# Rescheduling the lead-in: bias transposes, warm-up matmuls, and the first weight Gram block with its diagonal

A Trainium2 kernel in raw Bass, reviewed for correctness before it was run.

## The reference

~~~python
import numpy as np
import jax
import jax.numpy as jnp
def _softmax(x, axis=-1):
    return jax.nn.softmax(x, axis=axis)
def _gelu(x):
    return jax.nn.gelu(x, approximate=True)
def _silu(x):
    return jax.nn.silu(x)
def _sigmoid(x):
    return jax.nn.sigmoid(x)
def _layernorm(x, axis=-1, eps=1e-05):
    m = jnp.mean(x, axis=axis, keepdims=True)
    v = jnp.var(x, axis=axis, keepdims=True)
    return (x - m) / jnp.sqrt(v + eps)
def _scatter_add(tgt, idx, src, axis=0):
    return tgt.at[idx].add(src)
def _segment_sum(src, seg, n):
    return jax.ops.segment_sum(src, seg, n)
kernel_name = 'mk_xattn_seq_d1_seqx_r2_432b35'
def setup_inputs(seed: int=0):
    np.random.seed(seed)
    _w = jnp.asarray
    def _rec_inputs():
        import jax
        import jax.numpy as jnp
        _rk = jax.random.key(seed)
        x = -0.0005207 + 1.001 * jax.random.normal(jax.random.fold_in(_rk, 1), (16, 256, 512), jnp.float32)
        _lenS = 256 - jax.random.randint(jax.random.fold_in(_rk, 7), (16,), 0, max(1, 256 // 4) + 1, jnp.int32)
        _lenS2 = 256 - jax.random.randint(jax.random.fold_in(_rk, 8), (16,), 0, max(1, 256 // 4) + 1, jnp.int32)
        _ctx_1024P = jax.random.normal(jax.random.fold_in(_rk, 11), (16, 16, 512), jnp.float32)
        _ctx_1024c = jax.random.dirichlet(jax.random.fold_in(_rk, 511), 0.3 * jnp.ones((16,), jnp.float32), (16, 256))
        _ctx_1024t = jnp.einsum('bsk,bkd->bsd', _ctx_1024c, _ctx_1024P)
        _ctx_1024t = _ctx_1024t * jax.lax.rsqrt(jnp.mean(jnp.square(_ctx_1024t)) + 1e-12) * 0.953939
        ctx_1024 = 4.13588e-05 + 0.999923 * (_ctx_1024t + 0.3 * jax.random.normal(jax.random.fold_in(_rk, 611), (16, 256, 512), jnp.float32))
        fside_BxSx2_0 = jax.random.uniform(jax.random.fold_in(_rk, 13), (16, 256, 2), jnp.float32, 0.0, 0.999707)
        fside_BxS2x2_0 = jax.random.uniform(jax.random.fold_in(_rk, 14), (16, 256, 2), jnp.float32, 0.0, 0.999884)
        _validS = jnp.arange(256)[None, :] < _lenS[:, None]
        _validS2 = jnp.arange(256)[None, :] < _lenS2[:, None]
        _causal = jnp.tril(jnp.ones((256, 256), dtype=bool))
        mask_BxS2_bf1 = jnp.ones((16, 256), dtype=bool)
        return (x, ctx_1024, fside_BxSx2_0, fside_BxS2x2_0, mask_BxS2_bf1)
    x, ctx_1024, fside_BxSx2_0, fside_BxS2x2_0, mask_BxS2_bf1 = _rec_inputs()
    def _L0_xattn_setup():
        import jax, jax.numpy as jnp
        import numpy as np
        LN_EPS = 1e-05
        def _ln(x, g, b):
            mu = jnp.mean(x, axis=-1, keepdims=True)
            var = jnp.var(x, axis=-1, keepdims=True)
            return (x - mu) * jax.lax.rsqrt(var + LN_EPS) * g + b
        key = jax.random.key(seed)
        ks = jax.random.split(key, 16)
        B, L, T, D, H = (4, 256, 1024, 512, 16)
        Dh = D * 4
        s = 0.02
        return {'queries': jax.random.normal(ks[0], (B, L, D), jnp.float32), 'tokens': jax.random.normal(ks[1], (B, T, D), jnp.float32), 'token_mask': jnp.ones((B, T), jnp.bool_), 'query_coords': jax.random.uniform(ks[2], (B, L, 2), jnp.float32), 'token_coords': jax.random.uniform(ks[3], (B, T, 2), jnp.float32), 'q_norm_g': jnp.ones((D,), jnp.float32), 'q_norm_b': jnp.zeros((D,), jnp.float32), 'kv_norm_g': jnp.ones((D,), jnp.float32), 'kv_norm_b': jnp.zeros((D,), jnp.float32), 'in_proj_w': jax.random.normal(ks[4], (3 * D, D), jnp.float32) * s, 'in_proj_b': jnp.zeros((3 * D,), jnp.float32), 'out_proj_w': jax.random.normal(ks[5], (D, D), jnp.float32) * s, 'out_proj_b': jnp.zeros((D,), jnp.float32), 'spatial_scale': jnp.ones((H,), jnp.float32), 'spatial_offset': jnp.zeros((H,), jnp.float32), 'mlp_norm_g': jnp.ones((D,), jnp.float32), 'mlp_norm_b': jnp.zeros((D,), jnp.float32), 'mlp_w1': jax.random.normal(ks[6], (Dh, D), jnp.float32) * s, 'mlp_b1': jnp.zeros((Dh,), jnp.float32), 'mlp_w2': jax.random.normal(ks[7], (D, Dh), jnp.float32) * s, 'mlp_b2': jnp.zeros((D,), jnp.float32)}
    _L0_xattn_all = _L0_xattn_setup()
    _L0_xattn_in = {k: v for k, v in _L0_xattn_all.items() if k in ('q_norm_g', 'q_norm_b', 'kv_norm_g', 'kv_norm_b', 'in_proj_w', 'in_proj_b', 'out_proj_w', 'out_proj_b', 'spatial_scale', 'spatial_offset', 'mlp_norm_g', 'mlp_norm_b', 'mlp_w1', 'mlp_b1', 'mlp_w2', 'mlp_b2')}
    del _L0_xattn_all
    return {'x': x, 'ctx_1024': ctx_1024, 'fside_BxSx2_0': fside_BxSx2_0, 'fside_BxS2x2_0': fside_BxS2x2_0, 'mask_BxS2_bf1': mask_BxS2_bf1, 'L0_xattn_q_norm_g': _L0_xattn_in['q_norm_g'], 'L0_xattn_q_norm_b': _L0_xattn_in['q_norm_b'], 'L0_xattn_kv_norm_g': _L0_xattn_in['kv_norm_g'], 'L0_xattn_kv_norm_b': _L0_xattn_in['kv_norm_b'], 'L0_xattn_in_proj_w': _L0_xattn_in['in_proj_w'], 'L0_xattn_in_proj_b': _L0_xattn_in['in_proj_b'], 'L0_xattn_out_proj_w': _L0_xattn_in['out_proj_w'], 'L0_xattn_out_proj_b': _L0_xattn_in['out_proj_b'], 'L0_xattn_spatial_scale': _L0_xattn_in['spatial_scale'], 'L0_xattn_spatial_offset': _L0_xattn_in['spatial_offset'], 'L0_xattn_mlp_norm_g': _L0_xattn_in['mlp_norm_g'], 'L0_xattn_mlp_norm_b': _L0_xattn_in['mlp_norm_b'], 'L0_xattn_mlp_w1': _L0_xattn_in['mlp_w1'], 'L0_xattn_mlp_b1': _L0_xattn_in['mlp_b1'], 'L0_xattn_mlp_w2': _L0_xattn_in['mlp_w2'], 'L0_xattn_mlp_b2': _L0_xattn_in['mlp_b2']}
def reference(x, ctx_1024, fside_BxSx2_0, fside_BxS2x2_0, mask_BxS2_bf1, L0_xattn_q_norm_g, L0_xattn_q_norm_b, L0_xattn_kv_norm_g, L0_xattn_kv_norm_b, L0_xattn_in_proj_w, L0_xattn_in_proj_b, L0_xattn_out_proj_w, L0_xattn_out_proj_b, L0_xattn_spatial_scale, L0_xattn_spatial_offset, L0_xattn_mlp_norm_g, L0_xattn_mlp_norm_b, L0_xattn_mlp_w1, L0_xattn_mlp_b1, L0_xattn_mlp_w2, L0_xattn_mlp_b2):
    import jax
    import jax.numpy as jnp
    def _L0_xattn_ref(queries, tokens, token_mask, query_coords, token_coords, q_norm_g, q_norm_b, kv_norm_g, kv_norm_b, in_proj_w, in_proj_b, out_proj_w, out_proj_b, spatial_scale, spatial_offset, mlp_norm_g, mlp_norm_b, mlp_w1, mlp_b1, mlp_w2, mlp_b2):
        import jax, jax.numpy as jnp
        import numpy as np
        LN_EPS = 1e-05
        def _ln(x, g, b):
            mu = jnp.mean(x, axis=-1, keepdims=True)
            var = jnp.var(x, axis=-1, keepdims=True)
            return (x - mu) * jax.lax.rsqrt(var + LN_EPS) * g + b
        B, L, D = queries.shape
        T = tokens.shape[1]
        H = spatial_scale.shape[0]
        hd = D // H
        q = _ln(queries, q_norm_g, q_norm_b)
        kv = _ln(tokens, kv_norm_g, kv_norm_b)
        qp = q @ in_proj_w[:D].T + in_proj_b[:D]
        kp = kv @ in_proj_w[D:2 * D].T + in_proj_b[D:2 * D]
        vp = kv @ in_proj_w[2 * D:].T + in_proj_b[2 * D:]
        qh = qp.reshape(B, L, H, hd).transpose(0, 2, 1, 3)
        kh = kp.reshape(B, T, H, hd).transpose(0, 2, 1, 3)
        vh = vp.reshape(B, T, H, hd).transpose(0, 2, 1, 3)
        scores = jnp.einsum('bhld,bhtd->bhlt', qh, kh) / np.sqrt(hd).astype(np.float32)
        diff = query_coords[:, :, None, :] - token_coords[:, None, :, :]
        dist = jnp.sqrt(jnp.maximum(jnp.sum(diff * diff, axis=-1), 0.0))
        bias = -spatial_scale[None, :, None, None] * dist[:, None] + spatial_offset[None, :, None, None]
        scores = scores + bias
        key_padding = ~token_mask
        scores = jnp.where(key_padding[:, None, None, :], -jnp.inf, scores)
        attn = jax.nn.softmax(scores, axis=-1)
        attn_out = jnp.einsum('bhlt,bhtd->bhld', attn, vh)
        attn_out = attn_out.transpose(0, 2, 1, 3).reshape(B, L, D)
        attn_out = attn_out @ out_proj_w.T + out_proj_b
        x = queries + attn_out
        h = _ln(x, mlp_norm_g, mlp_norm_b)
        h = jax.nn.gelu(h @ mlp_w1.T + mlp_b1, approximate=False)
        x = x + (h @ mlp_w2.T + mlp_b2)
        return x
    x = _L0_xattn_ref(x, ctx_1024, mask_BxS2_bf1, fside_BxSx2_0, fside_BxS2x2_0, L0_xattn_q_norm_g, L0_xattn_q_norm_b, L0_xattn_kv_norm_g, L0_xattn_kv_norm_b, L0_xattn_in_proj_w, L0_xattn_in_proj_b, L0_xattn_out_proj_w, L0_xattn_out_proj_b, L0_xattn_spatial_scale, L0_xattn_spatial_offset, L0_xattn_mlp_norm_g, L0_xattn_mlp_norm_b, L0_xattn_mlp_w1, L0_xattn_mlp_b1, L0_xattn_mlp_w2, L0_xattn_mlp_b2)
    return x
_drawn_inputs = setup_inputs
def setup_inputs(seed=0):
    import zlib
    import numpy as np
    out = dict(_drawn_inputs(seed))
    spreads = {'L0_xattn_q_norm_g': (1.0, 0.6),
     'L0_xattn_q_norm_b': (0.0, 2.0),
     'L0_xattn_kv_norm_g': (1.0, 0.6),
     'L0_xattn_kv_norm_b': (0.0, 0.42),
     'L0_xattn_in_proj_b': (0.0, 0.1),
     'L0_xattn_out_proj_b': (0.0, 0.1),
     'L0_xattn_spatial_scale': (1.0, 0.6),
     'L0_xattn_spatial_offset': (0.0, 2.0),
     'L0_xattn_mlp_norm_g': (1.0, 0.2),
     'L0_xattn_mlp_norm_b': (0.0, 0.348),
     'L0_xattn_mlp_b1': (0.0, 0.1),
     'L0_xattn_mlp_b2': (0.0, 0.1)}
    factors = {'fside_BxSx2_0': 8.0, 'fside_BxS2x2_0': 8.0}
    for name, (base, spread) in spreads.items():
        noise = np.random.default_rng([zlib.crc32(name.encode()), seed]).standard_normal(out[name].shape)
        drawn = base * np.exp(spread * noise) if base else spread * noise
        out[name] = jnp.asarray(drawn.astype(out[name].dtype))
    for name, factor in factors.items():
        out[name] = (out[name] * factor).astype(out[name].dtype)
    return out
~~~

## The kernel before

This version passed the check below.

Parts that the change does not touch are left out, as marked.

~~~python
import itertools
from contextlib import ExitStack
import concourse.bass as bass
from concourse import mybir
F32 = mybir.dt.float32
F16 = mybir.dt.float16
BF16 = mybir.dt.bfloat16
U8 = mybir.dt.uint8
ALU = mybir.AluOpType
ACT = mybir.ActivationFunctionType
AX = mybir.AxisListType
P = 128
LN_EPS = 1e-05
TINY = 1e-20
HI, LO = 0, 1
PASSES = ((HI, HI), (HI, LO), (LO, HI))
W_SCALE = 2.0 ** 10
W_SCALE_WIDE = 2.0 ** 14
A_SCALE = 2.0 ** 10
H_SCALE = 2.0 ** 10
P_SCALE = 2.0 ** 14
class Gate:
    def __init__(self, engine):
        self.engine, self.reached = engine, {}
    def wait_ge(self, sem, value):
        if value > self.reached.get(id(sem), 0):
            self.reached[id(sem)] = value
            self.engine.wait_ge(sem, value)
def due(slot, first, every, count):
    k, rest = divmod(slot - first, every)
    return (k,) if rest == 0 and 0 <= k < count else ()
def build_block(nc, x, ctx, tok_xy, q_xy, mask, w_qkv, w_o, w_1, w_2, cols, b_o, b_2, sp_scale, sp_offset, out, w2_dram):
    B, L, D = x.shape
    T = ctx.shape[1]
    H = sp_scale.shape[1]
    HD = D // H
    FF = w_1.shape[1]
    KT = D // P
    LC, TC = L // P, T // P
    HG, HPG = H // 4, 4
    MT = FF // P
    N_ITEMS = B * H
    N_HG = B * HG
    N_TILES = B * LC
    SCORE_SCALE = float(HD) ** -0.5
    assert (B, L, T, D, HD, KT, HG, MT) == (16, 256, 256, 512, 32, 4, 4, 16)
    es = ExitStack()
    with es:
        ARENA, ARENA_END = 16512, 229344
# ... lines 50 to 61 left out
        CH, XT_RING, C_STAGES = 4, 3, 3
# ... lines 63 to 135 left out
        def bank(name):
            return es.enter_context(nc.psum_tensor(name, [P, 512], F32))
# ... lines 138 to 143 left out
        def sem(name):
            return es.enter_context(nc.semaphore(name))
        def sems(name, count):
            return [sem(f"{name}{i}") for i in range(count)]
        DMA = 16
        G_Q, B_Q, G_KV, B_KV, B_IN, G_M, B_M, B_1 = 0, 4, 8, 12, 16, 28, 32, 36
        SEC_Q, SEC_K, SEC_V, SEC_O = range(4)
        ITEM, GROUP, BATCH = 1, HPG, H
        W1, W2 = range(2)
        N_CHUNKS = MT // CH
        FIRST = 2 * H
        FIRST_HG = FIRST // HPG
        FIRST_TILES = 2 * LC
        SPLIT = N_ITEMS - FIRST
        def n_split(i):
            return i - FIRST + 1
        UP = 31
        DOWN = UP + 6
        N_STEPS = B * MT
        FIRST_SLOT, LAST_SLOT = -32, DOWN + N_STEPS + 4
# ... lines 164 to 186 left out
        ID_ONES, ID_HALF, ID_FILL, ID_STACK, ID_EYE = 1, 3, 4, 6, 8
        AT = {SEC_K: 0, SEC_Q: 1, SEC_V: 2, SEC_O: 3}
        N_W, AT_W1, AT_W2 = 12, 4, 8
        WSQ = (KT, 2 * KT, 2 * KT + 1, 2 * KT + 2)
        BIAS_K, BIAS_Q, BIAS_V, BIAS_1 = 2, 4, 5, 6
        GS = list(itertools.accumulate((2, 4, 1, 2) + (1, 1, 1, 2) + (1, 1, 1, 1)))
        GS_ALL = GS[-1] + 2
        GAINED_Q = GS[0] + 2
        TOTAL = (-30, -28, -4, -2) + tuple(range(0, 32, 4))
        NORM = (-28, -25, -3, -1) + tuple(range(1, 33, 4))
        GAIN = (-27, -24, -3, 0) + tuple(range(2, 34, 4))
# ... lines 198 to 214 left out
        GRAM = -2
        QK_PROJ = -7
        V_PROJ, O_PROJ, H_APPLY = (0, 4), (23, 25), (25, 27)
# ... lines 218 to 236 left out
        ROWS = 32 * (KT - 1) + 1
        ps_bias_1, ps_tot = ps_up[1], ps_up[0]
        MIX = {0: 0, 1: 1, 2: 0}
        BIASED = (0, 1, 2, 4, 5, 6, 7)
# ... lines 241 to 302 left out
        def sync_program(engine):
# ... lines 304 to 341 left out
            def h_turn(b, tt):
                gate.wait_ge(s_hlo, n_half(b, tt))
                gate.wait_ge(s_m1, MT * (b - 1))
                gate.wait_ge(s_wlo, n_piece(2 * N_CHUNKS - 3, KT - 1))
                e.dma_start_transpose(hT[:, b % 2, tt, :, :], h_nat[:, tt, :, :].rearrange("p w d -> p (w d)")).then_inc(s_ht[tt], DMA)
            def load_residual(t):
# ... lines 348 to 362 left out
            def load_weight(sec):
                e.dma_start(w_stage[sec][:], w_src(sec)).then_inc(s_w[sec - SEC_V], DMA)
            def load_quarters(sec):
                for k in range(KT):
                    e.dma_start(w_stage[sec][:, k, :], w_src(sec)[:, k, :]).then_inc((s_wk if sec == SEC_K else s_wq)[k], DMA)
            def load_chunk(n, half_of):
                if n >= C_STAGES:
                    gate.wait_ge(s_wlo, n_piece(n - C_STAGES, 2 * half_of + 1))
                    gate.wait_ge(s_brow, 3 + min(n - C_STAGES + 1, N_CHUNKS))
                dst = c_stage[n % C_STAGES][:, 2 * half_of:2 * half_of + 2, :]
                e.dma_start(dst, c_half(n, half_of)).then_inc(s_wc[n % C_STAGES][half_of], DMA)
            def store_w2(s):
                gate.wait_ge(s_wlo, n_piece(N_CHUNKS, s))
                e.dma_start(w2_dram[s], w2_stage(s)).then_inc(s_w2st[s % W2_RING], DMA)
            def load_small():
# ... lines 378 to 386 left out
            for slot in range(FIRST_SLOT, LAST_SLOT + 1):
                if slot == -32:
                    e.dma_start(cols_sb[:], cols).then_inc(s_cols, DMA)
                for sec, at_slot in ((SEC_K, -31), (SEC_Q, -29)):
                    if slot == at_slot:
                        load_quarters(sec)
                for sec, at_slot in ((SEC_V, -25), (SEC_O, -14)):
                    if slot == at_slot:
                        load_weight(sec)
                if slot == -28:
# ... lines 397 to 422 left out
                for tt in range(LC):
                    for b in due(slot, 18 + tt, BATCH, B):
                        load_residual(2 * b + tt)
                    for b in due(slot, DOWN + MT + 2 + tt, BATCH, B):
                        store_out(2 * b + tt)
                for step in due(slot, -6, 2 * ITEM, 2 * N_CHUNKS * 2):
                    load_chunk(*divmod(step, 2))
            for ring in range(X1_RING):
                last = (N_TILES - 1 - ring) // X1_RING
                e.wait_ge(s_store[ring], DMA * (last + 1))
        def tensor_program(engine):
            e, gate = engine, Gate(engine)
            def weight_bias(sec):
                gate.wait_ge(s_cols, DMA)
                b_ln = B_Q if sec == SEC_Q else B_KV
                if sec == SEC_V:
                    gate.wait_ge(s_row, ROW_Q)
                for k in range(KT):
                    if sec == SEC_V:
                        gate.wait_ge(s_w[0], DMA)
                    else:
                        gate.wait_ge((s_wk if sec == SEC_K else s_wq)[k], DMA)
                    for q in range(KT):
                        mm = e.matmul(ps_bias[sec][32 * q:32 * q + 1, 0:P], cols_sb[:, b_ln + k:b_ln + k + 1], w_stage[sec][:, k, q * P:(q + 1) * P],
# ... lines 447 to 452 left out
            def turn_bias_1():
                gate.wait_ge(s_row, ROW_1)
                for c in range(N_CHUNKS):
                    mm = e.transpose(bias_turned(ps_bias_1, c), rows_1[0:ROWS, c * P:(c + 1) * P], ident[0:ROWS, 0:ROWS])
                mm.then_inc(s_bturn)
# ... lines 458 to 474 left out
            def total(w):
                gate.wait_ge(s_mix, 4)
                if w >= 2:
                    gate.wait_ge(s_top, 1)
                gate.wait_ge(s_n2, w)
                if AT_W1 <= w < AT_W2:
                    gate.wait_ge(s_top, 1)
                    factors = mix_top[:].to_broadcast([P, P])
                else:
                    factors = (mix[:, MIX[w]:MIX[w] + 1] if w in MIX else one[:]).to_broadcast([P, P])
                if w in (AT[SEC_V], AT[SEC_O]):
                    gate.wait_ge(s_wsq, WSQ[w])
                    squares = sums[:, of_tensor(w)]
                elif w < AT_W1:
                    gate.wait_ge(s_wsq, WSQ[w])
                    squares = w_ssq[:, w, :]
                else:
                    gate.wait_ge(s_wh, w - AT_W1 + 1)
                    squares = ssq[:, w - AT_W1:w - AT_W1 + 1]
                parts = squares.shape[-1]
                for k in range(parts):
                    mm = e.matmul(ps_tot[:, of_tensor(w)], factors, squares[:, k:k + 1], start=(k == 0), stop=(k == parts - 1))
                mm.then_inc(s_tot)
            def mix_spread():
                gate.wait_ge(s_mix, 4)
                gate.wait_ge(s_id, ID_EYE)
                gate.wait_ge(s_n2, 2)
                e.matmul(spread_of, mix[:, 2:3].to_broadcast([P, P]), ident[:], start=True, stop=True).then_inc(s_spread)
            def gram(n):
                for half_of in range(2):
                    gate.wait_ge(s_wc[n % C_STAGES][half_of], n_staged(n))
                gate.wait_ge(s_top, 1)
                gate.wait_ge(s_n2, AT_W1 - 1 + n)
                gate.wait_ge(s_wh, n)
                for k in range(KT):
                    rows = upper_halves(n, k)
                    for q in range(KT):
                        block = rows[:, q * P:(q + 1) * P]
                        mm = e.matmul(gram_of, block, block, start=(k == 0 and q == 0), stop=(k == KT - 1 and q == KT - 1))
                mm.then_inc(s_gram)
            def qk_project():
                for G in range(N_HG):
                    b, hg = divmod(G, HG)
                    for which, sec in ((0, SEC_K), (1, SEC_Q)):
                        for tt in range(LC):
                            gate.wait_ge(s_xt[2 * which + tt], DMA * (b + 1))
                        gate.wait_ge(s_qklo, n_qk(G, which) - 1)
                        gate.wait_ge(s_wlo, AT[sec] + 1)
                        for k in range(KT):
                            for wp, xp in PASSES:
                                last = (k, wp, xp) == (KT - 1,) + PASSES[-1]
                                mm = e.matmul(ps_qk[:, which * L:(which + 1) * L], w_sec[sec][:, wp, k, hg * P:(hg + 1) * P],
                                              xT_of(b, which)[:, :, xp * KT + k, :], start=(k, wp, xp) == (0, 0, 0), stop=last)
                                if last:
                                    mm.then_inc(s_qk)
                                yield
            def vo_project():
                for use in vo_uses:
                    kind, b, tt = use
                    if kind == "v":
                        gate.wait_ge(s_xt[tt], DMA * (b + 1))
                        gate.wait_ge(s_wlo, AT[SEC_V] + 1)
                    else:
                        gate.wait_ge(s_alo, 4 * b + 4)
                        gate.wait_ge(s_wlo, AT[SEC_O] + 1)
                    gate.wait_ge(*vo_empty(use))
                    for k in range(KT):
                        for xp, wp in PASSES:
                            first, last = (k, xp, wp) == (0, 0, 0), (k, xp, wp) == (KT - 1,) + PASSES[-1]
                            if kind == "v":
                                mm = e.matmul(ps_vo[:], xT_of(b, 0)[:, tt, xp * KT + k, :],
                                              w_sec[SEC_V][:, wp, k, :], start=first, stop=last)
                            else:
                                mm = e.matmul(ps_vo[:], attnT[:, b % 2, xp, k, tt * P:(tt + 1) * P],
# ... lines 549 to 597 left out
            def mlp_up(s):
                b, m = divmod(s, MT)
                for tt in range(LC):
                    gate.wait_ge(s_ht[tt], DMA * (b + 1))
                gate.wait_ge(s_wlo, n_piece(N_CHUNKS - 1, KT - 1))
                gate.wait_ge(s_u, s - 1)
                gate.wait_ge(s_n2, N_W)
                gate.wait_ge(s_bcol, BIAS_1)
                for k in range(KT):
# ... lines 607 to 610 left out
            def mlp_down(s):
                b, m = divmod(s, MT)
                chunk, i = divmod(s, CH)
                gate.wait_ge(s_hidlo, chunk + 1)
                gate.wait_ge(s_w2[s % W2_RING], DMA * (s // W2_RING + 1))
                gate.wait_ge(s_whole, FIRST)
                gate.wait_ge(s_wh, 2 * N_CHUNKS)
                for tt in range(LC):
                    if m == 0:
                        gate.wait_ge(s_out, 2 * (b - 1) + tt + 1)
                    for hp, wp in PASSES:
                        mm = e.matmul(ps_down[tt][:], hid[:, chunk % HID_RING, i, hp, tt * P:(tt + 1) * P], w_2_sb[:, s % W2_RING, wp, :],
                                      start=(m == 0 and (hp, wp) == PASSES[0]), stop=(m == MT - 1 and (hp, wp) == PASSES[-1]))
                mm.then_inc(s_m2)
            def clear_rows():
                e.matmul(ps_bias_1[:], w_sec[SEC_K][:, HI, 0, 0:P], w_sec[SEC_K][:, HI, 0, :], start=True, stop=True)
            def warm(count, *banks):
                gate.wait_ge(s_id, ID_FILL)
                for n in range(count):
                    e.matmul(banks[n % len(banks)][:], fill[:, 0, 0:P], fill, start=True, stop=True)
            def keep_busy(bank, count):
                gate.wait_ge(s_wlo, AT[SEC_K] + 1)
                for _ in range(count):
                    e.matmul(bank[:], w_sec[SEC_K][:, HI, 0, 0:P], w_sec[SEC_K][:, HI, 0, :], start=True, stop=True)
            STEPS = KT * len(PASSES)
            SLOT_STEPS = 14
            VO_FILL = 6
            qk, vo, vo_ready = qk_project(), vo_project(), 0
            for slot in range(FIRST_SLOT, LAST_SLOT + 1):
                if slot == -32:
                    warm(10, ps_down[0], ps_down[1])
                    column_totals()
                for at_slot, count in ((-30, 1), (-28, 1), (-8, 12), (-6, 6)):
                    if slot == at_slot:
                        warm(count, ps_pv)
                if -1 <= slot < UP:
                    scores(slot + 1)
                for i in due(slot, 3, ITEM, FIRST):
                    turn(i)
                for sec, at_slot in ((SEC_K, -31), (SEC_Q, -29), (SEC_V, -3)):
                    if slot == at_slot:
                        weight_bias(sec)
                if slot == 0:
                    clear_rows()
                if slot == 4:
                    value_bias_out()
                for s in due(slot, UP, ITEM, N_STEPS):
                    mlp_up(s)
                for which in range(2):
                    for G in due(slot, QK_PROJ + 2 * which, GROUP, N_HG):
                        for _ in range(STEPS):
                            next(qk)
                for w in range(N_W):
                    if slot == TOTAL[w]:
                        total(w)
                if slot == -9:
                    mix_spread()
                    turn_bias(SEC_K)
                    turn_bias(SEC_Q)
                if slot == 1:
                    turn_bias(SEC_V)
                if slot == 18:
                    turn_bias_1()
                for n in due(slot, GRAM, CH, 2 * N_CHUNKS):
                    gram(n)
                for step in due(slot, 1, ITEM, MT):
                    w1_bias(*divmod(step, CH))
                for tt in range(2):
                    vo_ready += STEPS * len(due(slot, V_PROJ[tt], BATCH, B))
                    vo_ready += STEPS * len(due(slot, O_PROJ[tt], BATCH, B))
                vo_done = min(VO_FILL, vo_ready)
                for _ in range(vo_done):
                    next(vo)
                vo_ready -= vo_done
                for G in due(slot, 8, GROUP, FIRST_HG):
                    attend_whole(G)
                for G in due(slot, 9 + GROUP * FIRST_HG, GROUP, N_HG - FIRST_HG):
                    attend(FIRST_HG + G)
                for i in due(slot, UP, ITEM, N_ITEMS - 1 - UP):
                    scores(UP + 1 + i)
                if 0 <= slot < DOWN:
                    taken = 1 + (2 if due(slot, 3, ITEM, FIRST) else 0) + (5 if due(slot, 8, GROUP, FIRST_HG) else 0) + (6 if slot % 2 else 0) + (6 if slot >= UP else 0)
                    taken += vo_done + (1 if due(slot, 1, ITEM, MT) else 0) + (5 if due(slot, GRAM, CH, 2 * N_CHUNKS) else 0)
                    taken += 16 if slot == 4 else 0
                    gate.wait_ge(s_bcol, BIAS_Q)
                    gate.wait_ge(s_whole, min(slot - 3, FIRST))
                    keep_busy(ps_down[slot % 2], max(0, SLOT_STEPS - taken))
                for s in due(slot, DOWN, ITEM, N_STEPS):
                    mlp_down(s)
        def scalar_program(engine):
            e, gate = engine, Gate(engine)
            def columns_square():
                gate.wait_ge(s_cols, DMA)
                e.activation(cols_sq[:], cols_sb[:], ACT.Square).then_inc(s_colsq)
            def quarter_squares(sec):
                for k in range(KT):
                    gate.wait_ge((s_wk if sec == SEC_K else s_wq)[k], DMA)
                    gate.wait_ge(s_wsq, KT * AT[sec] - KT + k + 1)
                    e.activation(square_out[:, k * D:(k + 1) * D], w_stage[sec][:, k, :], ACT.Square,
                                 accum_out=w_ssq[:, AT[sec], k:k + 1]).then_inc(s_wsq)
            def weight_square(sec):
                w = AT[sec]
                gate.wait_ge(s_w[sec - SEC_V], DMA)
                gate.wait_ge(s_wsq, WSQ[w - 1])
                e.activation(square_out[:], w_stage[sec][:].rearrange("p k n -> p (k n)"), ACT.Square,
                             accum_out=sums[:, of_tensor(w)]).then_inc(s_wsq)
            def bias_row(sec):
                gate.wait_ge(s_brow, AT[sec] + 1)
                if sec == SEC_V:
                    gate.wait_ge(s_bturn, ROW_K)
                e.activation(row_of(sec)[0:ROWS, :], bias_rows(ps_bias[sec]), ACT.Copy).then_inc(s_row)
            def bias_rows_1():
                gate.wait_ge(s_brow, 3 + N_CHUNKS)
                gate.wait_ge(s_mkept, DMA)
                gate.wait_ge(s_colsum, 1)
                e.activation(rows_1[0:ROWS, :], ps_bias_1[0:ROWS, :], ACT.Copy).then_inc(s_row)
            def weight_hi(sec, pieces):
                gate.wait_ge(s_gs, GAINED_Q if sec == SEC_Q else GS[AT[sec]])
                for k in pieces:
                    scale = factor[:, 2:3] if sec == SEC_O else gain[:, sec, k:k + 1]
                    e.activation(w_sec[sec][:, HI, k, :], w_stage[sec][:, k, :], ACT.Copy, scale=scale).then_inc(s_whi)
            def w1_hi(c, k):
                gate.wait_ge(s_gs, GS[AT_W1 + c])
                gate.wait_ge(s_wlo, 2)
                gate.wait_ge(s_brow, 2)
                e.activation(w_1_sb[:, HI, k, c * D:(c + 1) * D], staged(c, k), ACT.Copy, scale=gain_1[:, c, k:k + 1]).then_inc(s_whi)
            def w2_hi(s):
                c, m = divmod(s, CH)
                gate.wait_ge(s_gs, GS[AT_W2 + c])
                gate.wait_ge(s_w2st[s % W2_RING], DMA * (s // W2_RING))
                e.activation(w_2_sb[:, s % W2_RING, HI, :], staged(N_CHUNKS + c, m), ACT.Copy, scale=w_2_scale[:, c:c + 1]).then_inc(s_whi)
            def v_hi(b, tt):
                gate.wait_ge(s_v, n_half(b, tt))
# ... lines 744 to 792 left out
            def up_out(s):
                chunk, i = divmod(s, CH)
                gate.wait_ge(s_m1, s + 1)
                gate.wait_ge(s_hidlo, chunk - U_RING + 1)
                gate.wait_ge(s_gs, GS[AT_W1 + 3])
                gate.wait_ge(s_bcol, BIAS_1)
                gate.wait_ge(s_wlo, n_piece(2 * N_CHUNKS - 2, KT - 1))
                e.activation(u[:, chunk % U_RING, i, :], ps_up[s % 2][:, 0:L], ACT.Identity, scale=up_scale[:, chunk % N_CHUNKS:chunk % N_CHUNKS + 1],
                             bias=bias_1[:, s % MT:s % MT + 1]).then_inc(s_u)
            def mlp_gelu(chunk):
                gate.wait_ge(s_u, CH * (chunk + 1))
                tile = u[:, chunk % U_RING, :, :]
                e.activation(tile, tile, ACT.Gelu).then_inc(s_gelu)
            for slot in range(FIRST_SLOT, LAST_SLOT + 1):
                if slot == -32:
                    columns_square()
                for k in due(slot, 2, 2, N_ITEMS // 2):
                    scaled_sums(k)
                for which in range(2):
                    for G in due(slot, QK_PROJ + 2 * which + 1, GROUP, N_HG):
                        qk_hi(G, which)
                for G in due(slot, 10, GROUP, N_HG):
                    if slot >= UP:
                        attn_hi(G)
                for i in due(slot, 4, ITEM, FIRST):
                    whole(i)
                for i in due(slot, 0, ITEM, N_ITEMS):
                    exps(i)
                for G in due(slot, 10, GROUP, N_HG):
                    if slot < UP:
                        attn_hi(G)
                for s in due(slot, UP, ITEM, N_STEPS):
                    up_out(s)
                for tt in range(TC):
                    for b in due(slot, V_PROJ[tt] + 2, BATCH, B):
                        v_hi(b, tt)
                for sec, at_slot in ((SEC_K, -26), (SEC_Q, -24), (SEC_V, 0)):
                    if slot == at_slot:
                        bias_row(sec)
                if slot == 17:
                    bias_rows_1()
                for sec, at_slot in ((SEC_K, -25), (SEC_Q, -20), (SEC_V, -3)):
                    if slot == at_slot:
                        weight_hi(sec, range(KT))
                for half_of in due(slot, 1, ITEM, 2):
                    weight_hi(SEC_O, range(2 * half_of, 2 * half_of + 2))
                for sec, at_slot in ((SEC_K, -31), (SEC_Q, -30)):
                    if slot == at_slot:
                        quarter_squares(sec)
                if slot == -6:
                    dist_sqrt(0)
                for sec, at_slot in ((SEC_V, -6), (SEC_O, -4)):
                    if slot == at_slot:
                        weight_square(sec)
                for c in range(2):
                    if slot == -22:
                        dist_square(0, c)
                    for b in after_first(slot, -1 + c, 7 + c):
                        dist_square(b, c)
                for step in due(slot, 2, ITEM, MT):
                    w1_hi(*divmod(step, KT))
                for s in due(slot, 18, ITEM, MT):
                    w2_hi(s)
                for chunk in due(slot, UP + CH - 1, CH, B * N_CHUNKS):
                    mlp_gelu(chunk)
                for b in after_first(slot, 2, 10):
                    dist_sqrt(b)
        def vector_program(engine):
# ... lines 861 to 870 left out
            def mix_largest():
                gate.wait_ge(s_spread, 1)
                e.tensor_reduce(mix_top[:], spread_of, AX.X, ALU.max).then_inc(s_top)
            def diagonal(n):
                gate.wait_ge(s_gram, n + 1)
                gate.wait_ge(s_tot, AT_W1 + n + 1)
                gate.wait_ge(s_id, ID_EYE)
                gate.wait_ge(s_bturn, ROW_Q)
# ... lines 879 to 881 left out
            def square_norm(w):
                gate.wait_ge(s_tot, w + 2)
                mine, square = norm2[:, w:w + 1], ps_tot[:, of_tensor(w)]
                if w in BIASED:
                    bias = {AT[s]: s for s in (SEC_K, SEC_Q, SEC_V)}.get(w, 5 + w - AT_W1)
                    gate.wait_ge(s_mix, 4)
                    e.tensor_scalar(mine, square, bias_d[:, bias:bias + 1], TINY, ALU.add, ALU.max).then_inc(s_n2)
                else:
                    e.tensor_scalar(mine, square, TINY, None, ALU.max).then_inc(s_n2)
            def gains(w):
                gate.wait_ge(s_pow, w + 1)
# ... lines 893 to 895 left out
                if w < AT[SEC_O]:
                    sec = {AT[s]: s for s in (SEC_K, SEC_Q, SEC_V)}[w]
                    g = G_Q if sec == SEC_Q else G_KV
                    e.tensor_scalar(gain[:, sec, :], cols_sb[:, g:g + KT], my_inv, W_SCALE, ALU.mult, ALU.mult).then_inc(s_gs)
                    if sec != SEC_V:
                        e.tensor_scalar(b_scale[:, sec:sec + 1], my_inv, A_SCALE, None, ALU.mult).then_inc(s_gs)
                elif w == AT[SEC_O]:
                    e.tensor_scalar(factor[:, 2:3], my_inv, W_SCALE_WIDE, None, ALU.mult).then_inc(s_gs)
                    e.scalar_tensor_tensor(out=factor[:, 3:4], in0=mine, scalar=1.0 / (A_SCALE * W_SCALE_WIDE),
                                           in1=norm[:, AT[SEC_V]:AT[SEC_V] + 1], op0=ALU.mult, op1=ALU.mult).then_inc(s_gs)
                elif w < AT_W2:
                    c = w - AT_W1
                    e.tensor_scalar(gain_1[:, c, :], cols_sb[:, G_M:G_M + KT], my_inv, W_SCALE_WIDE, ALU.mult, ALU.mult).then_inc(s_gs)
                    if c == N_CHUNKS - 1:
                        e.tensor_scalar(up_scale[:], norm[:, AT_W1:AT_W2], 1.0 / (H_SCALE * W_SCALE_WIDE), None, ALU.mult).then_inc(s_gs)
                else:
                    c = w - AT_W2
                    e.tensor_scalar(w_2_scale[:, c:c + 1], my_inv, W_SCALE_WIDE, None, ALU.mult).then_inc(s_gs)
            def score_factors():
                key, query = slice(AT[SEC_K], AT[SEC_K] + 1), slice(AT[SEC_Q], AT[SEC_Q] + 1)
                e.scalar_tensor_tensor(out=factor[:, 0:1], in0=norm[:, query], scalar=-SCORE_SCALE / A_SCALE ** 2,
                                       in1=norm[:, key], op0=ALU.mult, op1=ALU.mult).then_inc(s_gs)
                e.scalar_tensor_tensor(out=factor[:, 1:2], in0=inv[:, query], scalar=A_SCALE ** 2 / SCORE_SCALE,
                                       in1=inv[:, key], op0=ALU.mult, op1=ALU.mult).then_inc(s_gs)
            def hidden_norm():
                e.tensor_tensor(hid_norm[:, 0, :], norm[:, AT_W2:N_W], norm[:, AT_W1:AT_W2], ALU.mult).then_inc(s_n2)
                gate.wait_ge(s_n2, N_W + 1)
                e.tensor_tensor(hid_norm[:, 1, :], hid_norm[:, 0, :], hid_norm[:, 0, :], ALU.mult).then_inc(s_n2)
                gate.wait_ge(s_n2, N_W + 2)
                e.tensor_reduce(norm2[:, N_W:N_W + 1], hid_norm[:, 1, :], AX.X, ALU.add).then_inc(s_n2)
                gate.wait_ge(s_n2, N_W + 3)
                e.tensor_scalar(norm2[:, N_W:N_W + 1], norm2[:, N_W:N_W + 1], TINY, None, ALU.max).then_inc(s_n2)
            def hidden_scales():
                gate.wait_ge(s_pow, N_W + 1)
# ... lines 930 to 936 left out
            def small_scale():
                gate.wait_ge(s_gs, GS[AT[SEC_Q]])
                e.tensor_scalar(scale_neg[:], scale_neg[:], factor[:, 1:2], -1.0, ALU.mult, ALU.mult).then_inc(s_cst)
                e.tensor_scalar(offset_sb[:], offset_sb[:], factor[:, 1:2], None, ALU.mult).then_inc(s_cst)
            def bias_column(sec):
# ... lines 942 to 944 left out
                gate.wait_ge(s_bcol, 2 * AT[sec] + 1)
                gate.wait_ge(s_gs, GAINED_Q if sec == SEC_Q else GS[AT[sec]])
                e.tensor_scalar(bias_qkv[:, part], bias_qkv[:, part], b_scale[:, sec:sec + 1], None, ALU.mult).then_inc(s_bcol)
            def bias_v_spread():
# ... lines 949 to 971 left out
            def w1_lo(c, k):
                gate.wait_ge(s_whi, n_hi(AT_W1 + c, k))
                gate.wait_ge(s_brow, 3)
                if k >= KT // 2:
# ... lines 976 to 978 left out
            def w2_lo(s):
                c, m = divmod(s, CH)
                gate.wait_ge(s_whi, n_hi(AT_W2, s))
                e.scalar_tensor_tensor(out=w_2_sb[:, s % W2_RING, LO, :], in0=staged(N_CHUNKS + c, m), scalar=w_2_scale[:, c:c + 1],
                                       in1=w_2_sb[:, s % W2_RING, HI, :], op0=ALU.mult, op1=ALU.subtract).then_inc(s_wlo)
            def masks():
# ... lines 985 to 1015 left out
            def score_max(i):
# ... lines 1017 to 1019 left out
                gate.wait_ge(s_exp, 2 * (i - SOFT_RING) + 2)
                gate.wait_ge(s_gs, GS[AT[SEC_Q]])
                for lc in range(LC):
                    e.tensor_tensor_reduce(soft[:, ring, lc, :], ps_s[:, lc * T:(lc + 1) * T], soft[:, ring, lc, :], factor[:, 0:1],
# ... lines 1024 to 1056 left out
                e.bn_aggr(mean_var[:, 4 + tt, :], stats[:, 4 + tt, :]).then_inc(s_hag)
                gate.wait_ge(s_hag, t + 1)
                gate.wait_ge(s_hrs, t - 1)
                e.tensor_scalar(shift[:, 4 + tt:5 + tt], mean_var[:, 4 + tt, 0:1], -1.0, None, ALU.mult)
                e.tensor_scalar(var_eps[:, 4 + tt:5 + tt], mean_var[:, 4 + tt, 1:2], LN_EPS, H_SCALE ** -2, ALU.add, ALU.mult).then_inc(s_hve)
            def hid_lo(chunk):
                gate.wait_ge(s_hidhi, chunk + 1)
                e.scalar_tensor_tensor(out=hid[:, chunk % HID_RING, :, LO, :], in0=u[:, chunk % U_RING, :, :], scalar=hid_scale[:, chunk % N_CHUNKS:chunk % N_CHUNKS + 1],
                                       in1=hid[:, chunk % HID_RING, :, HI, :], op0=ALU.mult, op1=ALU.subtract).then_inc(s_hidlo)
            def mlp_out(t):
                tile = x1[:, t % X1_RING, :]
                gate.wait_ge(s_m2, MT * (t // 2 + 1))
                gate.wait_ge(s_xb2, t + 1)
                e.scalar_tensor_tensor(out=tile, in0=ps_down[t % 2][:], scalar=factor[:, 4:5], in1=tile, op0=ALU.mult, op1=ALU.add).then_inc(s_out)
            for slot in range(FIRST_SLOT, LAST_SLOT + 1):
                if slot == -31:
                    column_sums()
                for i in due(slot, 0, ITEM, N_ITEMS):
                    score_max(i)
                for k in due(slot, 2, 2, N_ITEMS // 2):
                    inverse(k)
                for b, n in at_tile(slot, (-30, -29, -17, -17), (-30, -30, -28, -28), (1, 2, 4, 4), (9, 10, 15, 15)):
                    norm_stats(b, n)
                    norm_aggregate(b, n)
                for b, which in at_pair(slot, (-29, -17), (-30, -28), (2, 4), (10, 15)):
                    norm_eps(b, which)
                if slot == -30:
                    mix_columns()
                if slot == -8:
                    mix_largest()
                for n in due(slot, GRAM + 1, CH, 2 * N_CHUNKS):
                    diagonal(n)
                for w in range(N_W):
                    if slot == NORM[w]:
                        square_norm(w)
                    if slot == GAIN[w]:
                        gains(w)
                if slot == 31:
                    hidden_norm()
                if slot == 33:
                    hidden_scales()
                if slot == -26:
                    small_negate()
                if slot == -21:
                    bias_column(SEC_K)
                if slot == -5:
                    bias_column(SEC_Q)
                    masks()
                    score_factors()
                if slot == 3:
                    bias_v_spread()
                if slot == 5:
                    bias_out()
                if slot == 21:
                    bias1_columns()
                for tt in range(LC):
                    for b in due(slot, O_PROJ[tt] + 2, BATCH, B):
                        add_residual(b, tt)
                        h_stats(b, tt)
                    for b in due(slot, DOWN + MT, BATCH, B):
                        mlp_out(2 * b + tt)
                for i in due(slot, 3 + FIRST, ITEM, SPLIT):
# ... lines 1119 to 1124 left out
                for G in due(slot, 10, GROUP, N_HG):
                    if slot >= UP:
                        attn_lo(G)
                for chunk in due(slot, UP + CH + 1, CH, B * N_CHUNKS):
                    hid_lo(chunk)
                for sec, pieces, at_slot in ((SEC_K, range(1), -26), (SEC_K, range(1, KT), -25), (SEC_Q, range(KT), -20),
                                            (SEC_V, range(KT), -3)):
                    if slot == at_slot:
                        weight_lo(sec, pieces)
                for half_of in due(slot, 1, ITEM, 2):
# ... lines 1135 to 1151 left out
        def gpsimd_program(engine):
            e, gate = engine, Gate(engine)
            def norm_root(w):
                gate.wait_ge(s_n2, w + 1 if w < N_W else N_W + 4)
                gate.wait_ge(s_id, ID_HALF)
                e.tensor_tensor(norm[:, w:w + 1], norm2[:, w:w + 1], half[:, 0, 0:1], ALU.pow).then_inc(s_pow)
# ... lines 1158 to 1183 left out
            def h_hi(b, tt):
                gate.wait_ge(s_hap, n_half(b, tt))
                gate.wait_ge(s_ht[tt], DMA * b)
                if tt == 1:
                    gate.wait_ge(s_wh, 2 * N_CHUNKS)
                e.tensor_scalar(h_nat[:, tt, HI, :], x1_n[:], 1.0, 1.0, ALU.mult, ALU.mult).then_inc(s_hhi)
            def dist_sum(b):
# ... lines 1191 to 1215 left out
            def hid_hi(chunk):
                gate.wait_ge(s_gelu, chunk + 1)
                gate.wait_ge(s_m2, CH * (chunk - HID_RING + 1))
                gate.wait_ge(s_gs, GS_ALL)
                gate.wait_ge(s_wlo, n_piece(2 * N_CHUNKS - 1, KT - 1))
                e.tensor_scalar(hid[:, chunk % HID_RING, :, HI, :], u[:, chunk % U_RING, :, :], hid_scale[:, chunk % N_CHUNKS:chunk % N_CHUNKS + 1], 1.0,
                                ALU.mult, ALU.mult).then_inc(s_hidhi)
# ... lines 1223 to 1289 left out
def kernel(**inputs):
# ... lines 1291 to 1295 left out
    B, L, D = x.shape
# ... lines 1297 to 1317 left out
    for name, v in lay.items():
        arrays[f"in_{name}"] = np.ascontiguousarray(v)
        aps.append(nc.dram_tensor(f"in_{name}", v.shape, mybir.dt.from_np(v.dtype), kind="ExternalInput").ap())
    out = nc.dram_tensor("out_0", x.shape, F32, kind="ExternalOutput").ap()
    x1 = nc.dram_tensor("x1_scratch", (B * L // P, P, D), F32).ap()
# ... lines 1323 to 1325 left out
~~~

## The change

The change re-times the prologue of a hand-synchronised attention and MLP kernel so that the engines block each other less before the main slots begin. The ScalarE copy of the key bias row moves behind the key weight split. The two bias transposes on TensorE are spread over slots -8 and -6, which lets the key projection run before the query bias is turned, and the filler matmuls at slot -8 drop from 12 to 8. The first Gram product and its diagonal each move one slot later, and every Gram product now waits for one more `square_norm`, so that the shared PSUM bank has been read before it is written again.

~~~diff
--- before.py
+++ after.py
@@ -503,9 +503,9 @@
             def gram(n):
                 for half_of in range(2):
                     gate.wait_ge(s_wc[n % C_STAGES][half_of], n_staged(n))
                 gate.wait_ge(s_top, 1)
-                gate.wait_ge(s_n2, AT_W1 - 1 + n)
+                gate.wait_ge(s_n2, AT_W1 + n)
                 gate.wait_ge(s_wh, n)
                 for k in range(KT):
                     rows = upper_halves(n, k)
                     for q in range(KT):
@@ -639,9 +639,9 @@
             for slot in range(FIRST_SLOT, LAST_SLOT + 1):
                 if slot == -32:
                     warm(10, ps_down[0], ps_down[1])
                     column_totals()
-                for at_slot, count in ((-30, 1), (-28, 1), (-8, 12), (-6, 6)):
+                for at_slot, count in ((-30, 1), (-28, 1), (-8, 8), (-6, 6)):
                     if slot == at_slot:
                         warm(count, ps_pv)
                 if -1 <= slot < UP:
                     scores(slot + 1)
@@ -664,16 +664,20 @@
                     if slot == TOTAL[w]:
                         total(w)
                 if slot == -9:
                     mix_spread()
+                if slot == -8:
                     turn_bias(SEC_K)
+                if slot == -6:
                     turn_bias(SEC_Q)
                 if slot == 1:
                     turn_bias(SEC_V)
                 if slot == 18:
                     turn_bias_1()
-                for n in due(slot, GRAM, CH, 2 * N_CHUNKS):
-                    gram(n)
+                if slot == GRAM + 1:
+                    gram(0)
+                for n in due(slot, GRAM + CH, CH, 2 * N_CHUNKS - 1):
+                    gram(n + 1)
                 for step in due(slot, 1, ITEM, MT):
                     w1_bias(*divmod(step, CH))
                 for tt in range(2):
                     vo_ready += STEPS * len(due(slot, V_PROJ[tt], BATCH, B))
@@ -825,9 +829,9 @@
                     up_out(s)
                 for tt in range(TC):
                     for b in due(slot, V_PROJ[tt] + 2, BATCH, B):
                         v_hi(b, tt)
-                for sec, at_slot in ((SEC_K, -26), (SEC_Q, -24), (SEC_V, 0)):
+                for sec, at_slot in ((SEC_K, -24), (SEC_Q, -24), (SEC_V, 0)):
                     if slot == at_slot:
                         bias_row(sec)
                 if slot == 17:
                     bias_rows_1()
@@ -1083,10 +1087,12 @@
                 if slot == -30:
                     mix_columns()
                 if slot == -8:
                     mix_largest()
-                for n in due(slot, GRAM + 1, CH, 2 * N_CHUNKS):
-                    diagonal(n)
+                if slot == GRAM + 2:
+                    diagonal(0)
+                for n in due(slot, GRAM + 1 + CH, CH, 2 * N_CHUNKS - 1):
+                    diagonal(n + 1)
                 for w in range(N_W):
                     if slot == NORM[w]:
                         square_norm(w)
                     if slot == GAIN[w]:
~~~

## The check

The check is the build for the chip, then a run in the instruction-level simulator with its race detector on. The run must end, and the outputs must be finite and agree with the reference within bounds. The ways it can end:

A. it passes
B. a data race: two accesses to the same memory (SBUF, PSUM or DRAM) that nothing orders, a PSUM bank conflict among them
C. a semaphore race: a wait that different increments can meet, or an increment or clear that is not ordered with a wait and can change what the wait sees
D. deadlock or hang: instructions wait on each other for ever, whether the build finds the cycle, the simulator stops, or the run times out
E. NaN or inf turns up in an output or on the way
F. wrong values: finite, but they differ from the reference by more than the check allows
G. a read of memory that was never written or still holds another tile's data, or an access out of bounds
H. the build refuses the kernel: no space, an operand or instruction that the hardware rules do not allow, or a check of the builder such as low-precision accumulation
I. the chip stops the program with an error

## The review, before the run

**Gram, totals and norms (highest risk).** The waits imply that `gram_of`, `spread_of` and `ps_tot` share a PSUM bank, and `ps_tot` is `ps_up[0]`. A TensorE write there must not overlap a VectorE read.
- Old order: TensorE ran `total(3)` then `gram(0)` in slot -2. VectorE ran `diagonal(0)` before `square_norm(3)` in slot -1, so `s_gram` ordered the bank.
- New order: VectorE runs `square_norm(3)` in slot -1 and `diagonal(0)` in slot 0. That norm's read is now unprotected unless `gram(0)` waits for it.
- `gate.wait_ge(s_n2, AT_W1 + n)` gives 4 for n=0, which is exactly the increment of `square_norm(3)`. The TensorE gate had reached only 3, in `total(3)`, so the wait is really emitted.
- `total(4)` in slot 0 waits `s_wh` >= 1, so it writes the bank only after `diagonal(0)`.
- For n=1..7, `gram(n)` in slot 4n-2 waits for `square_norm(3+n)`, scheduled on VectorE in slot 4n-3. `gram(7)` waits for 11, supplied by `square_norm(10)` in slot 25, while the Gram is in slot 26.

**Trip counts.** `due(slot, GRAM + CH, CH, 2 * N_CHUNKS - 1)` yields k=0..6 at slots 2..26, hence `gram(1)`..`gram(7)` in their old slots. The diagonals fall at 3..27. With the separate n=0 calls there are eight of each, so `s_gram` and `s_wh` still end at 8.

**Deadlock around slot 0.**
- `square_norm(3)` needs `s_tot` >= 5, given by `total(3)` in TensorE slot -2, before the moved Gram.
- VectorE slot 0 starts with `score_max(0)`, which needs `scores(0)`. TensorE issues that early in slot -1, ahead of `gram(0)`.
- `diagonal(0)` then needs only `gram(0)`. No cycle.

**Bias transposes.**
- `turn_bias(SEC_K)` in slot -8 needs the key row, now copied in ScalarE slot -24 after `weight_hi(SEC_K)`. That split depends on VectorE `gains(0)` in slot -27, and nothing in the chain waits on `s_row`.
- VectorE `bias_column(SEC_K)` in slot -21 sits ahead of `weight_lo(SEC_Q)` in slot -20. TensorE reaches slot -8 needing nothing later from VectorE than `square_norm(1)` in slot -25.
- The key projection in slot -7 waits `s_wlo` >= 1, from VectorE slot -25.
- `turn_bias(SEC_Q)` in slot -6 precedes the query projection in slot -5. That projection's waits on `s_wlo` and `s_qklo` may sit behind the bias columns, which this order allows for.

**PSUM under the bias rows.**
- `warm(8, ps_pv)` now runs before the row waits. The old kernel already ran `warm(1, ps_pv)` in slots -30 and -28, right after the key and query `weight_bias` calls, with no row wait. Neither row can therefore be in `ps_pv`.
- Turned biases cannot be there either, because the old fillers in slots -8 and -6 would have overwritten them.
- The old key projection in slot -7 likewise rules out `ps_qk` for turned data, since it has no `s_bcol` wait.
- `keep_busy` waits `s_bcol` >= `BIAS_Q` before touching `ps_down`.
- Eight fillers still write the whole `ps_pv` bank, so initialisation is unaffected.

**SBUF rows.** `turn_bias(SEC_Q)` now reads its row later, after the first `s_qk` increment. The two reuses that the waits suggest are explicit: `bias_row(SEC_V)` waits `s_bturn` at `ROW_K`, and `diagonal` waits it at `ROW_Q`.

**Other.** `s_row` and `s_bturn` keep their K, Q, V order, so their thresholds mean the same. Each touched semaphore keeps its one incrementing engine. No shape, dtype or arithmetic changes.

**Least trusted place.** `turn_bias(SEC_Q)` behind the key projection. An omitted wait could have relied on the old order, either `bias_column(SEC_K)` waiting for both turns or a buffer reuse ordered only through `s_qk`. The visible code gives no such case, and visible reuses carry direct waits.

Chances: A 80%, B 7%, C 1%, D 7%, E 1%, F 2%, G 1%, H 0.5%, I 0.5%.

Forecast: A.

## The result

The version passed the check. It also gave the right result on a Trainium2 chip.

## An earlier try

An earlier version of this change failed with a data race:

~~~text
PsumBankConflict: PSUM bank conflict (core 0): PE WRITE(ps_up0) and the earlier DVE READ(ps_up0) both use PSUM bank 4, partitions 0-31, and nothing orders them: the earlier instruction is DVE instruction #60 and engine PE is only synchronized with DVE instructions through #59. Two engines may not access one 2048-byte PSUM bank within the same 32-partition quadrant at the same time, reads included and whether or not their bytes overlap (here partitions 0-127 on DVE and 0-127 on PE): the bank is one single-ported RAM per partition and the hardware does not arbitrate. On trn2 the NEFF runs to completion and NRT reports TRAINIUM_NC_ERROR_TYPE_PSUM_COLLISION (NRT_EXEC_COMPLETED_WITH_ERR, code 1004), a colliding read can return corrupted data and a colliding Activation or DVE write is mostly dropped; measured for every pairing of a PE write, an Activation read or write and a DVE read or write in one block, clean across quadrants and across banks. Order the two with a semaphore wait, or put them on different banks. (neuron-cc's scheduler fences such pairs, in a pass concourse does not run; Tile serializes the accesses to each PSUM bank.)
[cut]
~~~

From that version to this one:

~~~diff
--- before.py
+++ after.py
@@ -498,19 +498,19 @@
             def mix_spread():
                 gate.wait_ge(s_mix, 4)
                 gate.wait_ge(s_id, ID_EYE)
                 gate.wait_ge(s_n2, 2)
                 e.matmul(spread_of, mix[:, 2:3].to_broadcast([P, P]), ident[:], start=True, stop=True).then_inc(s_spread)
             def gram(n):
                 for half_of in range(2):
                     gate.wait_ge(s_wc[n % C_STAGES][half_of], n_staged(n))
                 gate.wait_ge(s_top, 1)
-                gate.wait_ge(s_n2, AT_W1 - 1 + n)
+                gate.wait_ge(s_n2, AT_W1 + n)
                 gate.wait_ge(s_wh, n)
                 for k in range(KT):
                     rows = upper_halves(n, k)
                     for q in range(KT):
                         block = rows[:, q * P:(q + 1) * P]
                         mm = e.matmul(gram_of, block, block, start=(k == 0 and q == 0), stop=(k == KT - 1 and q == KT - 1))
                 mm.then_inc(s_gram)
             def qk_project():
                 for G in range(N_HG):
~~~

## Which parts matter

Each of these was run through the same check:

- the change without its part at lines 507 to 507 (from `gate.wait_ge(s_n2, AT_W1 - 1 + n)`) of the kernel before: failed with a data race ("PsumBankConflict: PSUM bank conflict (core 0): PE WRITE(ps_up0) and the earlier DVE READ(ps_up0) both use PSUM bank 4, partitions 0-31, and nothing orders them: the earlier instruction is DVE instruction #60 and engine PE is only synchronized with DVE instructions through #59. Two engines may not access one 2048-byte PSUM bank within the same 32-partition quadrant at the same time, reads included and whether or not their bytes overlap (here partitions 0-127 on DVE and 0-127 on PE): the bank is one single-ported RAM per partition and the hardware does not")
- the change without its part at lines 643 to 643 (from `for at_slot, count in ((-30, 1), (-28, 1), (-8, 12), (-6, 6)):`) of the kernel before: passed the check
- the change without its part at lines 668 to 669 (from `turn_bias(SEC_K)`) of the kernel before: passed the check

## Why

**The bank of totals and Gram products.** This is the place the runs decide. `total(3)` writes `ps_tot[:, of_tensor(w)]` and `square_norm(3)` reads it on VectorE. `gram(0)` then writes `gram_of`. `ps_tot` is `ps_up[0]`, and the tool message names `ps_up0` on both sides.

Before the change, the order came from VectorE's program. TensorE issued `total(3)` and `gram(0)` in slot -2. VectorE ran `diagonal(0)` and then `square_norm(3)` in slot -1. Since `diagonal(0)` waits for `s_gram`, the read in `square_norm(3)` came after the Gram write.

After the move, `square_norm(3)` is in VectorE slot -1 and `diagonal(0)` in slot 0. The read no longer sits behind `s_gram`, so `gram(0)` must wait for it.

`gate.wait_ge(s_n2, AT_W1 + n)` does that. `AT_W1` is 4, and `square_norm(w)` makes `s_n2` equal to `w + 1`, so the value 4 is the increment of `square_norm(3)`. The increment hangs on the `tensor_scalar` that reads the bank, so it marks the end of that read.

The small slip is the old threshold, which gives 3 for n=0. `total(3)` had already waited for 3, so the wait would add nothing. The earlier try had exactly this and failed: "engine PE is only synchronized with DVE instructions through #59". The run with only this part left out failed with the same message. Instruction #60 cannot be counted out from the printed lines. That it is `square_norm(3)` follows from the move and from the one-line repair.

**No deadlock from the higher threshold.** With the old placement the new value would close a cycle. In VectorE slot -1, `diagonal(0)` came first and `square_norm(3)` second. `gram(0)` in TensorE slot -2 would wait for `square_norm(3)`, which stands behind `diagonal(0)`, which waits for `gram(0)`. The same holds if only the Gram had moved. Neither was run. In the new code `square_norm(3)` comes first and its one wait is met by `total(3)`, which TensorE issues before `gram(0)`. The move and the threshold therefore belong together.

**The next write.** `total(4)` waits for `s_wh` of 1, and `gram(1)` also asks for `s_wh` of 1. This puts both after `diagonal(0)`, if that routine raises `s_wh`, as these waits suggest; the line is left out.

**Trip counts.** `gram(0)` and `diagonal(0)` run once each. `due(slot, GRAM + CH, CH, 2 * N_CHUNKS - 1)` gives k from 0 to 6, so `gram(1)` to `gram(7)` run in slots 2 to 26, as before. Eight Grams and eight diagonals remain.

**Bias turns and fillers.** The run without the split of the two turns passed, so both at slot -9 also passes the check with the rest of the change. The run with 12 fillers at slot -8 passed too. Neither part by itself is needed to pass. At slot -8 `warm` writes only `ps_pv`, with the same product each time, so 8 or 12 of them leave the same bank contents.

**Not settled.** `gram(1)` to `gram(7)` keep their slots and passed in the old kernel with the smaller threshold, although it does not cover `square_norm(3 + n)`. Some wait in the omitted lines must have ordered them, or else order came indirectly. Whether those seven need the raised value is not run. The later `bias_row(SEC_K)` was not run without the rest of the change, and no timing is shown.

## On a chip

A chip run gave the right result, so little stays open here beyond speed, which nothing above shows. One right run does not by itself prove the PSUM order: by the Trainium skill's page "PSUM — Partial Sum Buffer" the hardware does not arbitrate a collision, and near the edge of the overlap a read can be wrong without the error being raised. The assurance on order rests on the wait in the code and on the race detector.

## The review in hindsight

The forecast was right, and the deciding step was the right one: "That norm's read is now unprotected unless `gram(0)` waits for it", followed by working the threshold out as 4 and checking that TensorE "had reached only 3". The earlier try and the run without that wait failed at this bank, in the way that step predicts.

The least trusted place, `turn_bias(SEC_Q)` behind the key projection, proved harmless: the change passes with the turns split and with both at slot -9.

One point is left unexplained, though the new kernel does not depend on it. For n=1..7 the review showed that `gram(n)` now waits for `square_norm(3+n)` and that this wait can be met. The old value, 4 for `gram(1)`, does not cover `square_norm(4)`, which raises `s_n2` to 5 in slot 1, while `gram(1)` runs in slot 2 and `diagonal(1)` in slot 3. The old kernel passed all the same, so the order in the review's account of `gram(0)` does not explain those trips. The review did not remark on this.

## What to carry to other kernels

When an instruction is moved on one engine, list the reads and writes that its old place ordered for free, and find the wait that takes over each one. Work out the threshold as a number and compare it with what that engine has already waited for, since a wait one increment short can add nothing. In PSUM do this per bank and quadrant, reads included, because separate columns of one bank still collide. Before raising a threshold, check in the other engine's program order that the awaited increment does not stand behind something the waiter must produce.
